# A change to a kernel

A Trainium2 kernel in raw Bass. Each change is traced through the code before it is run; then its result is given, and at the end why.

## The inputs

From the reference program:

~~~python
kernel_name = 'mk_decoder_postln_d1_seqx_r8_eb86b8'
~~~

The reference program's inputs, by name, type and shape:

~~~text
x: float32 [8, 128, 512]
ctx_4096: float32 [8, 128, 512]
mask_1x1xSxS2_ff0: float32 [1, 1, 128, 128]
L0_attn_w_in: float32 [1284, 512]
L0_attn_conv_w: float32 [768, 4]
L0_attn_conv_b: float32 [768]
L0_attn_A_log: float32 [4]
L0_attn_D: float32 [4]
L0_attn_dt_bias: float32 [4]
L0_attn_w_out: float32 [512, 512]
L0_attn_ln1_w: float32 [512]
L0_attn_ln2_w: float32 [512]
L0_attn_gate_w: float32 [1792, 512]
L0_attn_up_w: float32 [1792, 512]
L0_attn_down_w: float32 [512, 1792]
L0_xattn_Wq: float32 [4096, 512]
L0_xattn_Wk: float32 [1024, 512]
L0_xattn_Wv: float32 [1024, 512]
L0_xattn_Wo: float32 [512, 4096]
L0_xattn_q_norm_w: float32 [128]
L0_xattn_k_norm_w: float32 [128]
L0_ffn_router_w: float32 [4, 512]
L0_ffn_A: float32 [4, 16, 512]
L0_ffn_B: float32 [4, 512, 16]
~~~

## The kernel

This version passes the check below. Parts that the changes do not touch are left out, as marked.

~~~python
from contextlib import ExitStack
import concourse.bass as bass
from concourse import mybir
B, L, DM = 8, 128, 512
P = 128
KT = DM // P
HALF = 4
NTOK = HALF * L
NH, DSTATE, DCONV = 4, 128, 4
NCONV = 6
NPIECE = NCONV + NH
INTER = 1792
MLP_IT = INTER // (2 * P)
GROUPS, GH, HD = 8, 4, 128
NE, RANK = 4, 16
# ... lines 16 to 18 left out
def build_program(nc, x, ctx_t, mask, consts, fold_in, chan, rows, w_dt, w_in, w_out, w_gu, w_dn,
# ... lines 20 to 25 left out
    X = mybir.AxisListType.X
    ctx = ExitStack()
    with ctx:
        def sb(where, name, shape, dt=fp32):
            return where.enter_context(nc.sbuf_tensor(name, shape, dt))
        def sem(name):
            return ctx.enter_context(nc.semaphore(name))
        def f32(ap):
            return ap.bitcast(fp32)
        act_hi = sb(ctx, "act_hi", [P, KT, B * L], f32r)
        act_lo = sb(ctx, "act_lo", [P, KT, B * L], f32r)
        res = sb(ctx, "res", [P, B, DM])
# ... lines 38 to 42 left out
        ident, tri_half, strict = cst[:, 0:P], cst[:, P:2 * P], cst[:, 2 * P:3 * P]
# ... lines 44 to 50 left out
        rstd = sb(ctx, "rstd", [P, 48])
        bst = sb(ctx, "bst", [P, 2, 6])
        mv = sb(ctx, "mv", [P, 48, 2])
        with ExitStack() as m:
# ... lines 55 to 61 left out
            dt_sb = sb(m, "dt_sb", [P, B * NH])
# ... lines 63 to 69 left out
            zt = sb(m, "zt", [P, NH, B * L])
# ... lines 71 to 77 left out
        ctx_hi = sb(ctx, "ctx_hi", [P, KT, B * L], f32r)
        ctx_lo = sb(ctx, "ctx_lo", [P, KT, B * L], f32r)
        with ExitStack() as m:
            h_hi = sb(m, "h_hi", [P, 2, B * L], f32r)
            h_lo = sb(m, "h_lo", [P, 2, B * L], f32r)
            sg = sb(m, "sg", [P, 2, NTOK])
            hb = sb(m, "hb", [P, 2, NTOK])
            xre = sb(m, "xre", [P, B, DM])
        with ExitStack() as m:
# ... lines 87 to 103 left out
            ra_sb = sb(m, "ra_sb", [P, KT, NE + NE * RANK])
            bl_sb = sb(m, "bl_sb", [NE * RANK, DM])
            cmp_m = sb(m, "cmp_m", [P, 2, NE, NE])
            lg = sb(m, "lg", [P, B, NE])
            c1 = sb(m, "c1", [P, B, NE, NE])
            c2 = sb(m, "c2", [P, B, NE, NE])
            rank_t = sb(m, "rank_t", [P, B, NE])
            lmax = sb(m, "lmax", [P, B])
            ge = sb(m, "ge", [P, B, NE])
            gsum = sb(m, "gsum", [P, B])
            midt = sb(m, "midt", [NE * RANK, B, P])
            mr = sb(m, "mr", [P, B])
# ... lines 116 to 120 left out
            x2t = sb(m, "x2t", [P, 2, KT, P])
            mid = sb(m, "mid", [P, B, NE, RANK])
        bank = [ctx.enter_context(nc.psum_tensor(f"bank{i}", [P, 512], fp32)) for i in range(8)]
        ld_x = [sem(f"ld_x{b}") for b in range(B)]
# ... lines 125 to 136 left out
        n_ssq, n_var, n_rstd, n_x = sem("n_ssq"), sem("n_var"), sem("n_rstd"), sem("n_x")
        n_t, n_hi, n_lo, n_bn, n_mv = sem("n_t"), sem("n_hi"), sem("n_lo"), sem("n_bn"), sem("n_mv")
# ... lines 139 to 161 left out
        vch = sem("vch")
# ... lines 163 to 165 left out
        qtr_done, qp_done, qs_mm = sem("qtr_done"), sem("qp_done"), sem("qs_mm")
        qv_done, qr_done = sem("qv_done"), sem("qr_done")
        kv_mm, ksq_done, vhi_done, kraw_done = sem("kv_mm"), sem("ksq_done"), sem("vhi_done"), sem("kraw_done")
        kvar_done, kr_done, kn_done = sem("kvar_done"), sem("kr_done"), sem("kn_done")
        kt_mm, kt_ev = sem("kt_mm"), sem("kt_ev")
        s_mm, s_done, max_done, p_exp, p_rec, p_norm = (sem("s_mm"), sem("s_done"), sem("max_done"),
                                                        sem("p_exp"), sem("p_rec"), sem("p_norm"))
        pt_mm, pthi_done, ptlo_done = sem("pt_mm"), sem("pthi_done"), sem("ptlo_done")
        pv_mm, othi_done, otlo_done = sem("pv_mm"), sem("othi_done"), sem("otlo_done")
# ... lines 175 to 181 stand in the diff
        WKV_COL = 0
        WQ_COL = [1024, 1536, 3072, 3584]
        OUT_BANK = [6, 6, 6, 6, 6, 7, 6, 7]
# ... lines 185 to 190 stand in the diff
            return raw_b[:, (p - 4) * 512:(p - 3) * 512] if 4 <= p < 8 else raw_a[:, p % 8 * 512:(p % 8 + 1) * 512]
        @block.sync
        def _(sp_eng):
            def load_x(b):
                sp_eng.dma_start(res[:, b, :], x[b]).then_inc(ld_x[b], 16)
            def load_win(p):
                if p >= 8:
                    sp_eng.wait_ge(win_l, p - 7)
                sp_eng.dma_start(mamba_raw(p), w_in[p]).then_inc(ld_win[p % 8], 16)
# ... lines 200 to 244 left out
            sp_eng.wait_ge(n_x, 16)
# ... lines 246 to 262 left out
            sp_eng.wait_ge(n_x, 24)
            sp_eng.dma_start(mask_sb[:, :], mask).then_inc(ld_small[4], 16)
            sp_eng.dma_start(ra_sb[:, :, :], w_ra).then_inc(ld_lora[0], 16)
            sp_eng.dma_start(bl_sb[:, :], w_b).then_inc(ld_lora[1], 16)
# ... lines 267 to 276 left out
            with sp_eng.Fori(0, GROUPS - 1) as g:
                next_group(g)
            for b in range(B):
                sp_eng.wait_ge(n_x, 33 + b)
                sp_eng.dma_start(out[b], res[:, b, :]).then_inc(st_out, 16)
            sp_eng.wait_ge(st_out, 16 * B)
        @block.tensor
        def _(pe):
            mm = nc.tensor.matmul
            def mm3(o, l_hi, l_lo, r_hi, r_lo, first, last):
                mm(o, l_hi, r_hi, start=first, stop=False)
                mm(o, l_hi, r_lo, start=False, stop=False)
                return mm(o, l_lo, r_hi, start=False, stop=last)
            def norm_t(i, banks):
                pe.wait_ge(n_x, i + 1)
                if i >= 2:
                    pe.wait_ge(n_lo, i - 1)
                for k in range(KT):
                    t = nc.tensor.transpose(banks[i % 2][:, k * P:(k + 1) * P],
                                            xn[:, i % 2, k * P:(k + 1) * P], ident)
                t.then_inc(n_t, 1)
            order = [(n, p) for n in range(2) for p in range(NPIECE)]
            def in_step(f):
                n, p = order[f]
                pe.wait_ge(win_l, p + 1)
                pe.wait_ge(n_lo, 4 * n + 4)
# ... lines 303 to 308 left out
                for k in range(KT):
                    c0 = p * 512 + k * P
                    tok = slice(n * NTOK, (n + 1) * NTOK)
# ... lines 312 to 314 left out
            def dt_step(n):
                pe.wait_ge(dt_w, 2)
                pe.wait_ge(n_lo, 4 * n + 4)
# ... lines 318 to 324 left out
            def dt_turn(n):
                pe.wait_ge(dt_ev, n + 1)
                for j in range(HALF):
                    t = nc.tensor.transpose(bank[6][:, j * NH:(j + 1) * NH], dt_row[:, j * L:(j + 1) * L],
                                            ident[0:NH, 0:NH])
                t.then_inc(dt_t, 1)
            def ssm1(b):
                n, tok = b // HALF, slice(b % HALF * L, (b % HALF + 1) * L)
# ... lines 333 to 335 left out
                nc.tensor.transpose(bank[7][:, 0:P], xbc[:, n, 0, tok], ident).then_inc(xt_mm, 1)
# ... lines 337 to 339 left out
                mm(bank[2][:, :], strict, md[:, b % 2, :, :], start=True, stop=True).then_inc(cum_mm, 1)
                if b >= 2:
                    pe.wait_ge(att_done, b - 1)
                mm(bank[3 + b % 2][:, :], xbc[:, n, 1, tok], xbc[:, n, 2:6, tok], start=True, stop=True).then_inc(sc_mm, 1)
            def ssm2(b):
# ... lines 345 to 348 left out
                mm(bank[5][:, :], xtok[:, b % 2, :], att[:, :, :], start=True, stop=True).then_inc(y_mm, 1)
            def out_step(b):
# ... lines 351 to 354 left out
                elif b:
# ... lines 356 to 428 left out
            def dn_step(c, b):
# ... lines 430 to 434 left out
                elif b >= 2:
                    pe.wait_ge(o_add, 8 + 8 * c + b - 1)
                tok = slice(b * L, (b + 1) * L)
# ... lines 438 to 442 left out
            def kv_step(g, n, j):
# ... lines 444 to 450 left out
                tok = slice((4 * n + j) * L, (4 * n + j + 1) * L)
# ... lines 452 to 456 left out
            def mlp_step(c):
                first, last = (isinstance(c, int) and c == x for x in (0, MLP_IT - 1))
                if first:
                    pe.wait_ge(n_lo, 12)
# ... lines 461 to 465 left out
                if first:
                    pe.wait_ge(n_lo, 16)
                gu_step(c, 0, 1)
                gu_step(c, 1, 1)
                for b in range(B):
                    dn_step(c, b)
                    if last and b >= 3:
# ... lines 473 to 481 left out
            def q_step(g, n, h):
# ... lines 483 to 485 left out
                tok = slice(n * NTOK, (n + 1) * NTOK)
# ... lines 487 to 501 left out
            def qs_step(g, n):
# ... lines 503 to 506 left out
                mm(bank[7][:, 0:GH * 16], fold[:, :], qpart[:, n, :], start=True, stop=True).then_inc(qs_mm, 1)
            def kt_step(g, n):
                pe.wait_ge(kn_done, 2 * g + n + 1)
                wait_bank(g, 5 * n + 4)
                for j in range(HALF):
                    t = nc.tensor.transpose(bank[(5 * n + 4) % 2][:, j * P:(j + 1) * P], kraw[:, j, :], ident)
                t.then_inc(kt_mm, 1)
            def s_step(g, jj):
# ... lines 515 to 518 left out
                if not (isinstance(g, int) and t_i == 0):
                    pe.wait_ge(s_done, t_i)
                tok = slice(j * L, (j + 1) * L)
                for h in range(GH):
                    t = mm(bank[3][:, h * L:(h + 1) * L], q_t[:, n, h, tok], k_t[:, n, tok],
                           start=True, stop=True)
                t.then_inc(s_mm, 1)
            def pt_step(g, jj):
                t_i = 8 * g + jj
                pe.wait_ge(p_norm, t_i + 1)
                if not (isinstance(g, int) and t_i == 0):
                    pe.wait_ge(ptlo_done, t_i)
                for h in range(GH):
                    t = nc.tensor.transpose(bank[4][:, h * L:(h + 1) * L], pb[:, jj % 2, h, :], ident)
                t.then_inc(pt_mm, 1)
            def pv_step(g, jj):
                t_i = 8 * g + jj
                pe.wait_ge(ptlo_done, t_i + 1)
                if not (isinstance(g, int) and t_i == 0):
                    pe.wait_ge(otlo_done, t_i)
# ... lines 539 to 541 left out
            def d_step(g, jj):
                t_i = 8 * g + jj
                pe.wait_ge(otlo_done, t_i + 1)
                if not (isinstance(g, int) and t_i == 0):
                    pe.wait_ge(d_add, t_i)
                for h in range(GH):
                    hs = slice(h * L, (h + 1) * L)
                    c0 = WO_COL[h]
                    if jj == 0:
                        pe.wait_ge(wo_l, 4 * g + h + 1)
                    t = mm3(bank[6][:, :], ot_hi[:, hs], ot_lo[:, hs], w_hi[:, c0:c0 + 512],
                            w_lo[:, c0:c0 + 512], h == 0, h == GH - 1)
                t.then_inc(d_mm, 1)
            def slot(g, jj, lead=True, before=True):
# ... lines 556 to 567 left out
                pt_step(g, jj)
                if before:
                    d_step(*((g, jj - 1) if jj else (g - 1, 7)))
# ... lines 571 to 573 left out
            pe.wait_ge(n_lo, 20)
# ... lines 575 to 579 left out
            pe.wait_ge(n_lo, 24)
            q_step(0, 1, 0)
            pe.wait_ge(o_add, 8 + 8 * MLP_IT)
            pe.wait_ge(ld_small[7], 16)
            qs_step(0, 0)
            s_step(0, 0)
            slot(0, 0, before=False)
            with pe.Fori(0, GROUPS - 1) as g:
                for jj in range(1, 8):
                    slot(g, jj)
                slot(g + 1, 0)
            def lora_in(b):
                if b == 0:
                    pe.wait_ge(ld_lora[0], 16)
                pe.wait_ge(f_x2t, b + 1)
                o = bank[(2, 7)[b // 4]]
                for k in range(KT):
                    t = mm(o[:, b % 4 * RAC:(b % 4 + 1) * RAC], x2t[:, b % 2, k, :], ra_sb[:, k, :],
                           start=(k == 0), stop=(k == KT - 1))
                t.then_inc(ra_mm, 1)
            def f_norm_t(i):
                pe.wait_ge(n_x, i + 1)
                if i >= 26:
                    pe.wait_ge(f_x2t, i - 25)
                for k in range(KT):
                    t = nc.tensor.transpose(tb[i % 2][:, k * P:(k + 1) * P], res[:, i - 24, k * P:(k + 1) * P],
                                            ident)
# ... lines 607 to 638 stand in the diff
                slot(last, jj, lead=False)
            pe.wait_ge(kt_ev, 2 * GROUPS)
            pe.wait_ge(q_ev, 8 * GROUPS)
# ... lines 642 to 661 stand in the diff
            A = nc.scalar.activation
            def square(i):
                if i < 8:
                    act.wait_ge(ld_x[i], 16)
                else:
                    act.wait_ge(o_add, i - 7)
                if i >= 1:
                    act.wait_ge(n_ssq, i)
                A(junk[:, :], res[:, i % 8, :], ACT.Square, accum_out=stat[:, i:i + 1]).then_inc(n_ssq, 1)
            def norm_hi(i, banks):
                act.wait_ge(n_t, i + 1)
                b = i % 8
                A(act_hi[:, :, b * L:(b + 1) * L], banks[i % 2][:, :].rearrange("p (k n) -> p k n", k=KT),
                  ACT.Copy).then_inc(n_hi, 1)
            def win_hi(p):
                act.wait_ge(ld_win[p % 8], 16 * (p // 8 + 1))
                A(w_hi[:, p * 512:(p + 1) * 512], mamba_raw(p), ACT.Copy).then_inc(win_h, 1)
# ... lines 679 to 686 left out
            A(wdt_hi[:, :], wdt_raw[:, :], ACT.Copy).then_inc(dt_w, 1)
# ... lines 688 to 690 left out
            A(a2[:, :], row_sb[:, 2 * DM:2 * DM + NH], ACT.Exp).then_inc(setup_a, 1)
# ... lines 692 to 694 left out
            def in_evac(f):
                n, p = order[f]
                act.wait_ge(in_mm, f + 1)
                if p < NCONV:
# ... lines 699 to 703 left out
                    A(pre[:, q % 2, :, DCONV - 1:], bank[f % 2][:, :].rearrange("p (s n) -> p s n", s=HALF),
# ... lines 705 to 707 left out
                    A(cbuf[:, q % 3, :], bank[f % 2][:, :], ACT.Identity,
                      bias=cw[:, NCONV * DCONV + p:NCONV * DCONV + p + 1],
                      scale=cw[:, p * DCONV + DCONV - 1:p * DCONV + DCONV]).then_inc(conv_ev, 1)
                else:
# ... lines 712 to 714 left out
                    A(th[:, 0, :], bank[f % 2][:, :], ACT.Tanh, scale=0.5).then_inc(z_th, 1)
            def conv_tanh(q):
# ... lines 717 to 719 left out
                A(th[:, 1 + q % 2, :], cbuf[:, q % 3, :], ACT.Tanh).then_inc(conv_th, 1)
            def dt_evac(n):
# ... lines 722 to 724 left out
                A(dt_row[:, :], bank[6][0:NH, :], ACT.Copy).then_inc(dt_ev, 1)
            def dt_exp(n):
                act.wait_ge(dt_a, n + 1)
                A(sp[:, 2, :], sp[:, 1, :], ACT.Exp).then_inc(dt_exp_done, 1)
            def x_evac(b):
# ... lines 730 to 732 left out
                A(xtok[:, b % 2, :], bank[7][:, 0:P], ACT.Copy).then_inc(xt_ev, 1)
            def decay(b):
# ... lines 735 to 739 left out
                for h in range(NH):
                    t = A(em[:, b % 2, h, :], bank[2][:, h * L:(h + 1) * L], ACT.Exp, scale=a2[:, h:h + 1])
                t.then_inc(exp_done, 1)
            def y_split(b):
# ... lines 744 to 746 left out
                A(y_hi[:, b % 4, :, :], yb[:, b % 2, :, :], ACT.Copy).then_inc(yhi_done, 1)
# ... lines 748 to 803 left out
            def wout_hi(k):
# ... lines 805 to 807 left out
                A(w_hi[:, OUT_COL + k * 512:OUT_COL + (k + 1) * 512], raw_b[:, k * 512:(k + 1) * 512],
# ... lines 809 to 824 left out
            def gu_hi(c, i):
# ... lines 826 to 830 left out
                A(w_hi[:, GU_COL + i * 512:GU_COL + (i + 1) * 512], raw_a[:, i * 512:(i + 1) * 512],
# ... lines 832 to 858 left out
            def silu(c, m_i):
# ... lines 860 to 862 left out
                A(sg[:, m_i % 2, :], bank[(2, 4)[m_i % 2]][:, :], ACT.Silu).then_inc(silu_done, 1)
            def h_split(c, m_i):
# ... lines 865 to 868 left out
                A(h_hi[:, k, n * NTOK:(n + 1) * NTOK], hb[:, m_i % 2, :], ACT.Copy).then_inc(hhi_done, 1)
            def ctx_split(i):
                act.wait_ge(ld_ctx[i % 2], 16 * (i // 2 + 1))
                if i == 0:
                    act.wait_ge(o_mm, 8)
                    act.wait_ge(n_x, 16)
                A(ctx_hi[:, i // 2, i % 2 * 512:(i % 2 + 1) * 512],
                  raw_b[:, 1024 + i % 2 * 512:1536 + i % 2 * 512], ACT.Copy).then_inc(cx_h, 1)
            def mlp_step(c):
                first, last = (isinstance(c, int) and c == x for x in (0, MLP_IT - 1))
                for m_i in range(4):
# ... lines 880 to 892 left out
                    if last and m_i == 1:
# ... lines 894 to 897 left out
                if not last:
                    for i in range(4):
                        gu_hi(c + 1, i)
            def wkv_hi(g, i):
# ... lines 902 to 906 left out
                A(w_hi[:, WKV_COL + i * 512:WKV_COL + (i + 1) * 512], raw_b[:, i * 512:(i + 1) * 512],
                  ACT.Copy).then_inc(wkv_h, 1)
            def wq_hi(g, h):
# ... lines 910 to 914 left out
                A(w_hi[:, WQ_COL[h]:WQ_COL[h] + 512], raw_a[:, h * 512:(h + 1) * 512],
                  ACT.Copy).then_inc(wq_h, 1)
            def wo_hi(g, h):
# ... lines 918 to 922 left out
                A(w_hi[:, WO_COL[h]:WO_COL[h] + 512], raw_b[:, h * 512:(h + 1) * 512], ACT.Copy)\
# ... lines 924 to 928 left out
            def q_evac(g, n, h):
# ... lines 930 to 933 left out
                A(q2[:, h % 2, :], bank[(5 * n + h) % 2][:, :], ACT.Square).then_inc(qsq_done, 1)
                if not (isinstance(g, int) and 8 * g + 4 * n < 8):
                    act.wait_ge(s_mm, 8 * g + 4 * n - 4)
                A(q_t[:, n, h, :], bank[(5 * n + h) % 2][:, :], ACT.Copy).then_inc(q_ev, 1)
            def kv_evac(g, n, j):
# ... lines 939 to 944 left out
                A(junk[:, 0:HD], kv_bank(g, n, j)[:, 0:HD], ACT.Square, accum_out=kv[:, 0, j:j + 1])\
# ... lines 946 to 948 left out
                A(v_hi[:, n, j, :], kv_bank(g, n, j)[:, HD:2 * HD], ACT.Copy).then_inc(vhi_done, 1)
            def kt_evac(g, n):
# ... lines 951 to 956 left out
                A(k_t[:, n, :], bank[(5 * n + 4) % 2][:, :], ACT.Copy, scale=qk_w[:, 0:1]).then_inc(kt_ev, 1)
            def softmax_exp(g, jj):
                t_i = 8 * g + jj
                act.wait_ge(max_done, t_i + 1)
                for h in range(GH):
                    t = A(pb[:, jj % 2, h, :], pb[:, jj % 2, h, :], ACT.Exp, bias=nmax[:, jj % 2, h:h + 1],
                          accum_out=psum_[:, jj % 2, h:h + 1])
                t.then_inc(p_exp, 1)
            def pt_evac(g, jj):
# ... lines 966 to 968 left out
                A(pt_hi[:, :], bank[4][:, :], ACT.Copy).then_inc(pthi_done, 1)
            def ot_evac(g, jj):
# ... lines 971 to 973 left out
                A(ot_hi[:, :], bank[5][:, :], ACT.Copy).then_inc(othi_done, 1)
# ... lines 975 to 998 left out
            def res_copy(i):
                act.wait_ge(n_x, i + 1)
                A(res[:, i - 16, :], xn[:, i % 2, :], ACT.Copy).then_inc(res_x, 1)
# ... lines 1002 to 1017 left out
            with act.Fori(0, GROUPS - 1) as g:
                for jj in range(1, 8):
                    slot(g, jj)
                slot(g + 1, 0, refill=False)
            def x2_evac(b):
                act.wait_ge(n_t, 25 + b)
                if b >= 2:
                    act.wait_ge(ra_mm, b - 1)
                A(x2t[:, b % 2, :, :], tb[b % 2][:, :].rearrange("p (k n) -> p k n", k=KT), ACT.Copy)\
                    .then_inc(f_x2t, 1)
# ... lines 1028 to 1065 stand in the diff
            TT = nc.gpsimd.tensor_tensor
            def lo(dst, src, hi, done):
                TT(dst, src, f32(hi), ALU.subtract).then_inc(done, 1)
            def rsqrt(i):
                pool.wait_ge(n_var, i + 1)
                TT(rstd[:, i:i + 1], var[:, i:i + 1], pow_m[:, 0:1], ALU.pow).then_inc(n_rstd, 1)
            def win_rest(p):
                pool.wait_ge(win_h, p + 1)
                s = slice(p * 512, (p + 1) * 512)
                lo(w_lo[:, s], mamba_raw(p), w_hi[:, s], win_l)
# ... lines 1076 to 1084 left out
            TT(diag_d[:, :, :], d2[:, :].unsqueeze(2).to_broadcast([P, NH, L]),
               ident.unsqueeze(1).to_broadcast([P, NH, L]), ALU.mult).then_inc(diag_done, 1)
            TT(qk_w[:, :], chan_sb[:, nq:nq + 1], chan_sb[:, nq + 1:nq + 2], ALU.mult).then_inc(setup_p, 1)
            for p in range(2, 6):
                win_rest(p)
            def decay_in(b):
# ... lines 1091 to 1096 left out
                TT(md[:, b % 2, :, :], dt_sb[:, b * NH:(b + 1) * NH].unsqueeze(2).to_broadcast([P, NH, L]),
                   tri_half.unsqueeze(1).to_broadcast([P, NH, L]), ALU.mult).then_inc(md_done, 1)
            def decay_out(b):
                pool.wait_ge(exp_done, b + 1)
                TT(em[:, b % 2, :, :], em[:, b % 2, :, :], md[:, b % 2, :, :], ALU.mult).then_inc(em_done, 1)
# ... lines 1102 to 1109 left out
            def wout_rest(k):
                pool.wait_ge(wout_h, k + 1)
                s = slice(OUT_COL + k * 512, OUT_COL + (k + 1) * 512)
# ... lines 1113 to 1129 left out
            def gu_rest(c, i):
                pool.wait_ge(gu_h, 4 * c + i + 1)
                s = slice(GU_COL + i * 512, GU_COL + (i + 1) * 512)
                lo(w_lo[:, s], raw_a[:, i * 512:(i + 1) * 512], w_hi[:, s], gu_l)
            def dn_rest(c, i):
                pool.wait_ge(dn_h, 2 * c + i + 1)
                s = slice(DN_COL + i * 512, DN_COL + (i + 1) * 512)
# ... lines 1137 to 1156 left out
            def add_x(b):
                pool.wait_ge(ld_xre[b // HALF], 16)
                pool.wait_ge(n_x, 9 + b)
                TT(res[:, b, :], res[:, b, :], xre[:, b, :], ALU.add).then_inc(x_add, 1)
            def mlp_step(c):
                first, last = (isinstance(c, int) and c == x for x in (0, MLP_IT - 1))
                for m_i in range(4):
                    k, n = m_i % 2, m_i // 2
                    pool.wait_ge(hhi_done, 4 * c + m_i + 1)
                    tok = slice(n * NTOK, (n + 1) * NTOK)
# ... lines 1167 to 1173 left out
                    if last and m_i == 1:
# ... lines 1175 to 1178 left out
                if not last:
                    for i in range(4):
                        gu_rest(c + 1, i)
            def wkv_rest(g, i):
                pool.wait_ge(wkv_h, 2 * g + i + 1)
                s = slice(WKV_COL + i * 512, WKV_COL + (i + 1) * 512)
                lo(w_lo[:, s], raw_b[:, i * 512:(i + 1) * 512], w_hi[:, s], wkv_l)
            def wq_rest(g, h):
                pool.wait_ge(wq_h, 4 * g + h + 1)
                s = slice(WQ_COL[h], WQ_COL[h] + 512)
                lo(w_lo[:, s], raw_a[:, h * 512:(h + 1) * 512], w_hi[:, s], wq_l)
            def wo_rest(g, h):
                pool.wait_ge(wo_h, 4 * g + h + 1)
                s = slice(WO_COL[h], WO_COL[h] + 512)
# ... lines 1193 to 1197 left out
            def q_rsqrt(g, n):
                u = 2 * g + n
                pool.wait_ge(qv_done, u + 1)
                if not (isinstance(g, int) and u < 2):
                    pool.wait_ge(s_done, 4 * u - 4)
                TT(qr[:, 4 * n:4 * n + 4, :].rearrange("p h j -> p (h j)"),
                   qv[:, 4 * n:4 * n + 4, :].rearrange("p h j -> p (h j)"), pow_m[:, 0:4 * HALF], ALU.pow)\
                    .then_inc(qr_done, 1)
            def k_rsqrt(g, n):
# ... lines 1207 to 1209 left out
                TT(kv[:, 2, :], kv[:, 1, :], pow_m[:, 0:HALF], ALU.pow).then_inc(kr_done, 1)
            def p_scale(g, jj):
                pool.wait_ge(p_rec, 8 * g + jj + 1)
                TT(pb[:, jj % 2, :, :], pb[:, jj % 2, :, :],
                   prec[:, jj % 2, :].unsqueeze(2).to_broadcast([P, GH, L]), ALU.mult).then_inc(p_norm, 1)
# ... lines 1215 to 1248 left out
            last = GROUPS - 1
# ... lines 1250 to 1259 left out
        def _(dve):
            V = nc.vector
            TT, STT, TS = V.tensor_tensor, V.scalar_tensor_tensor, V.tensor_scalar
            count = [0]
            def link(ins):
                count[0] += 1
                ins.then_inc(vch, 1)
                dve.wait_ge(vch, count[0])
            def lo(dst, src, hi, done):
                TT(dst, src, f32(hi), ALU.subtract).then_inc(done, 1)
            def rms_var(i):
                dve.wait_ge(n_ssq, i + 1)
                TS(var[:, i:i + 1], stat[:, i:i + 1], 1.0 / DM, EPS, ALU.mult, ALU.add).then_inc(n_var, 1)
            def rms_x(i):
# ... lines 1274 to 1278 left out
                STT(xn[:, i % 2, :], res[:, i % 8, :], rstd[:, i:i + 1],
                    row_sb[:, i // 8 * DM:(i // 8 + 1) * DM], ALU.mult, ALU.mult).then_inc(n_x, 1)
# ... lines 1281 to 1286 left out
            V.memset(pre[:, :, :, :], 0.0).then_inc(setup_v, 1)
            V.memset(pow_m[:, :], -0.5).then_inc(setup_v, 1)
# ... lines 1289 to 1300 left out
            TT(wdt_lo[:, :], wdt_raw[:, :], f32(wdt_hi[:, :]), ALU.subtract).then_inc(dt_w, 1)
            dve.wait_ge(ld_small[2], 16)
            dve.wait_ge(ld_small[5], 16)
            TS(cw[:, :], chan_sb[:, 0:NCONV * DCONV + NCONV], 0.5, None, ALU.mult)
            TS(d2[:, :], row_sb[:, 2 * DM + NH:2 * DM + 2 * NH], 0.5, None, ALU.mult).then_inc(setup_v, 1)
            norm_lo(3, nb)
            dve.wait_ge(setup_a, 1)
            TS(a2[:, :], a2[:, :], -2.0, None, ALU.mult)
            V.tensor_copy(sp[:, 6, 0:NH], row_sb[:, 2 * DM + 2 * NH:2 * DM + 3 * NH]).then_inc(setup_v, 1)
            def conv(q, beside=None):
# ... lines 1311 to 1313 left out
                for k in (2, 1, 0):
                    t = STT(c, pre[:, q % 2, :, k:k + L], cw[:, p * DCONV + k:p * DCONV + k + 1], c,
                            ALU.mult, ALU.add)
                    if k == 0:
                        t.then_inc(conv_c, 1)
                    elif k == 1 and beside:
# ... lines 1320 to 1324 left out
                    else:
                        link(t)
            def conv_silu(q):
                dve.wait_ge(conv_th, q + 1)
                STT(xbc[:, q // NCONV, q % NCONV, :], th[:, 1 + q % 2, :], 1.0, cbuf[:, q % 3, :],
                    ALU.add, ALU.mult).then_inc(conv_out, 1)
            def z_silu(i):
# ... lines 1332 to 1334 left out
                STT(zt[:, h, n * NTOK:(n + 1) * NTOK], th[:, 0, :], 1.0, bank[f % 2][:, :], ALU.add, ALU.mult)\
                    .then_inc(z_out, 1)
            def dt_in(n):
                dve.wait_ge(dt_t, n + 1)
                bias = sp[:, 6, 0:NH].unsqueeze(1).to_broadcast([P, HALF, NH])
                link(TT(sp[:, 0, :].rearrange("p (b h) -> p b h", h=NH),
                        bank[6][:, 0:HALF * NH].rearrange("p (b h) -> p b h", h=NH), bias, ALU.add))
                link(TS(sp[:, 1, :], sp[:, 0, :], 0.0, None, ALU.min))
                link(TS(sp[:, 0, :], sp[:, 0, :], 0.0, None, ALU.max))
                link(TT(sp[:, 3, :], sp[:, 1, :], sp[:, 0, :], ALU.subtract))
                V.tensor_copy(sp[:, 1, :], sp[:, 3, :]).then_inc(dt_a, 1)
            def dt_out(n):
                dve.wait_ge(dt_exp_done, n + 1)
                link(TS(sp[:, 3, :], sp[:, 2, :], 2.0, None, ALU.add))
                link(V.reciprocal(sp[:, 4, :], sp[:, 3, :]))
                link(TT(sp[:, 3, :], sp[:, 2, :], sp[:, 4, :], ALU.mult))
                link(TT(sp[:, 4, :], sp[:, 3, :], sp[:, 3, :], ALU.mult))
                link(TS(sp[:, 5, :], sp[:, 4, :], 2.0 / (2 * ATANH_TERMS + 1), None, ALU.mult))
                for k in range(ATANH_TERMS - 1, 0, -1):
                    link(STT(sp[:, 5, :], sp[:, 5, :], 2.0 / (2 * k + 1), sp[:, 4, :], ALU.add, ALU.mult))
                link(STT(sp[:, 5, :], sp[:, 5, :], 2.0, sp[:, 3, :], ALU.add, ALU.mult))
                TT(dt_sb[:, n * HALF * NH:(n + 1) * HALF * NH], sp[:, 5, :], sp[:, 0, :], ALU.add)\
                    .then_inc(dt_done, 1)
            def att_mul(b):
# ... lines 1359 to 1364 left out
                link(TT(att[:, :, :], em[:, b % 2, :, :], bank[3 + b % 2][:, :].rearrange("p (h n) -> p h n", h=NH),
                        ALU.mult))
                TT(att[:, :, :], att[:, :, :], diag_d[:, :, :], ALU.add).then_inc(att_done, 1)
            def y_out(b):
# ... lines 1369 to 1372 left out
                TT(yb[:, b % 2, :, :], zt[:, :, b * L:(b + 1) * L],
                   bank[5][:, :].rearrange("p (h n) -> p h n", h=NH), ALU.mult).then_inc(y1_done, 1)
            def add_res(i, b, o):
                dve.wait_ge(o_mm, i + 1)
                TT(res[:, b, :], res[:, b, :], bank[o][:, :], ALU.add).then_inc(o_add, 1)
# ... lines 1378 to 1456 left out
            add_res(5, 5, OUT_BANK[5])
            rms_var(13)
            norm_lo(10, tb)
            rms_x(12)
            add_res(6, 6, OUT_BANK[6])
            rms_var(14)
            norm_lo(11, tb)
            rms_x(13)
            add_res(7, 7, OUT_BANK[7])
# ... lines 1466 to 1476 stand in the diff
                TS(var[:, i:i + 1], mv[:, i, 1:2], EPS, None, ALU.add).then_inc(n_var, 1)
            def ln_x(i):
                b = i % 8
                dve.wait_ge(n_rstd, i + 1)
                dve.wait_ge(n_t, i - 1)
                TS(xn[:, i % 2, :], res[:, b, :], mv[:, i, 0:1], rstd[:, i:i + 1], ALU.subtract, ALU.mult)\
                    .then_inc(n_x, 1)
            def ctx_rest(i):
                dve.wait_ge(cx_h, i + 1)
                cs = slice(i % 2 * 512, (i % 2 + 1) * 512)
                lo(ctx_lo[:, i // 2, cs], raw_b[:, 1024 + i % 2 * 512:1536 + i % 2 * 512],
                   ctx_hi[:, i // 2, cs], cx_l)
            def v_rest(g, n, j):
# ... lines 1490 to 1494 left out
                V.tensor_copy(kraw[:, j, :], kv_bank(g, n, j)[:, 0:HD]).then_inc(kraw_done, 1)
            def mlp_step(c):
                first, last = (isinstance(c, int) and c == x for x in (0, MLP_IT - 1))
                for m_i in range(4):
# ... lines 1499 to 1502 left out
                    TT(hb[:, m_i % 2, :], sg[:, m_i % 2, :], bank[(3, 5)[m_i % 2]][:, :], ALU.mult)\
# ... lines 1504 to 1513 left out
                for b in range(B):
# ... lines 1515 to 1520 left out
                    if last:
                        dve.wait_ge(o_add, 9 + 8 * c + b)
                        ln_stats(16 + b)
# ... lines 1524 to 1533 left out
            def k_var(g, n):
# ... lines 1535 to 1537 left out
                TS(kv[:, 1, :], kv[:, 0, :], 1.0 / HD, EPS, ALU.mult, ALU.add).then_inc(kvar_done, 1)
            def k_norm(g, n):
                dve.wait_ge(kr_done, 2 * g + n + 1)
                dve.wait_ge(kraw_done, 8 * g + 4 * n + 4)
                TT(kraw[:, :, :], kraw[:, :, :], kv[:, 2, :].unsqueeze(2).to_broadcast([P, HALF, HD]), ALU.mult)\
                    .then_inc(kn_done, 1)
            def q_part(g, n, h):
# ... lines 1545 to 1548 left out
                V.transpose(q2t[:, :], q2[:, h % 2, :]).then_inc(qtr_done, 1)
                dve.wait_ge(qtr_done, i + 1)
                V.tensor_reduce(qpart[:, n, h * 16:(h + 1) * 16], q2t[:, :].rearrange("p (t d) -> p t d", d=32),
                                X, ALU.add).then_inc(qp_done, 1)
            def q_var(g, n):
# ... lines 1554 to 1557 left out
                for tb in range(4):
                    rows_ = slice(32 * tb, 32 * tb + 32)
                    t = TS(qv[rows_, 4 * n:4 * n + 4, :].rearrange("p h j -> p (h j)"),
                           bank[7][rows_, 0:GH * 16].rearrange("p (c t) -> p c t", t=4)[:, :, tb],
                           HD * EPS, None, ALU.add)
                t.then_inc(qv_done, 1)
            def softmax_max(g, jj):
# ... lines 1565 to 1570 left out
                for h in range(GH):
                    t = STT(pb[:, jj % 2, h, :], bank[3][:, h * L:(h + 1) * L], qr[:, 4 * n + h, j:j + 1],
                            mask_sb[:, :], ALU.mult, ALU.add)
                t.then_inc(s_done, 1)
                dve.wait_ge(s_done, t_i + 1)
                V.tensor_reduce(nmax[:, jj % 2, :], pb[:, jj % 2, :, :], X, ALU.max, negate=True)\
                    .then_inc(max_done, 1)
            def softmax_rec(g, jj):
                dve.wait_ge(p_exp, 8 * g + jj + 1)
                V.reciprocal(prec[:, jj % 2, :], psum_[:, jj % 2, :]).then_inc(p_rec, 1)
            def pt_rest(g, jj):
                dve.wait_ge(pthi_done, 8 * g + jj + 1)
                lo(pt_lo[:, :], bank[4][:, :], pt_hi[:, :], ptlo_done)
            def ot_rest(g, jj):
                dve.wait_ge(othi_done, 8 * g + jj + 1)
                lo(ot_lo[:, :], bank[5][:, :], ot_hi[:, :], otlo_done)
            def add_out(g, jj):
                t_i = 8 * g + jj
                dve.wait_ge(d_mm, t_i + 1)
                TT(res[:, jj, :], res[:, jj, :], bank[6][:, :], ALU.add).then_inc(d_add, 1)
            def slot(g, jj, lead=True, before=True):
# ... lines 1592 to 1596 left out
                if j < 3:
# ... lines 1598 to 1601 left out
                    pt_rest(g, jj)
# ... lines 1603 to 1605 left out
                else:
                    pt_rest(g, jj)
# ... lines 1608 to 1610 left out
                if before:
                    add_out(*((g, jj - 1) if jj else (g - 1, 7)))
                softmax_rec(*turn)
                if j == 2:
                    q_var(pg, pn)
                ot_rest(g, jj)
# ... lines 1617 to 1630 left out
            softmax_rec(0, 0)
            slot(0, 0, before=False)
            with dve.Fori(0, GROUPS - 1) as g:
                for jj in range(1, 8):
                    slot(g, jj)
                slot(g + 1, 0)
            def ln2(i):
                b = i % 8
                dve.wait_ge(n_rstd, i + 1)
                TS(res[:, b, :], res[:, b, :], mv[:, i, 0:1], rstd[:, i:i + 1], ALU.subtract, ALU.mult).then_inc(n_x, 1)
            def last_mean(b):
# ... lines 1642 to 1683 stand in the diff
            link(t)
            for e in range(NE):
                if e:
                    t = V.memset(cmp_m[:, 0, e, 0:e], 1.0)
                if e < NE - 1:
                    t = V.memset(cmp_m[:, 1, e, e + 1:NE], 1.0)
            link(t)
# ... lines 1691 to 1713 stand in the diff
                dve.wait_ge(d_add, 8 * last + b + 1)
                ln_stats(24 + b)
                if b:
                    ln2(23 + b)
# ... lines 1718 to 1741 stand in the diff
           L0_attn_D, L0_attn_dt_bias, L0_attn_w_out, L0_attn_ln1_w, L0_attn_ln2_w, L0_attn_gate_w,
           L0_attn_up_w, L0_attn_down_w, L0_xattn_Wq, L0_xattn_Wk, L0_xattn_Wv, L0_xattn_Wo,
           L0_xattn_q_norm_w, L0_xattn_k_norm_w, L0_ffn_router_w, L0_ffn_A, L0_ffn_B):
    import numpy as np
    import concourse.bacc as bacc
    from concourse.bass_utils import run_bass_kernel_spmd
    a = np.asarray
    def pieces(w, cols):
        n = w.shape[0] // cols
# ... lines 1751 to 1756 left out
    w_q = pieces(L0_xattn_Wq, P).reshape(GROUPS, GH, P, 512).transpose(0, 2, 1, 3).reshape(GROUPS, P, 2048)
    wk, wv = (a(w).reshape(GROUPS, HD, KT, P).transpose(0, 3, 2, 1) for w in (L0_xattn_Wk, L0_xattn_Wv))
    w_o = a(L0_xattn_Wo).T.reshape(GROUPS, GH, HD, DM).transpose(0, 2, 1, 3).reshape(GROUPS, P, 2048)
# ... lines 1760 to 1762 left out
    arrays = {
        "x": a(x),
        "ctx_t": a(ctx_4096).reshape(B * L, KT, P).transpose(1, 2, 0),
# ... lines 1766 to 1779 left out
        "w_kv": np.concatenate([wk, wv], 3).reshape(GROUPS, P, 1024),
        "w_o": w_o,
        "w_ra": np.concatenate([a(L0_ffn_router_w), a(L0_ffn_A).reshape(NE * RANK, DM)], 0)
                  .reshape(NE + NE * RANK, KT, P).transpose(2, 1, 0),
        "w_b": a(L0_ffn_B).transpose(0, 2, 1).reshape(NE * RANK, DM),
# ... lines 1785 to 1793 left out
~~~

## The check

Each version is built for the chip and then run in the instruction-level simulator with its race detector on. The run must end, and the outputs must be finite and agree with the reference within bounds. A version can fail by a data race, a semaphore race, a deadlock, NaN or inf, wrong values, a read of memory that it has not written, or a refusal by the build. The simulator fills memory that was never written with NaN and refuses most reads of bytes that still belong to an earlier tile.

## Change 1, to the kernel above

~~~diff
--- before.py
+++ after.py
@@ -175,7 +175,7 @@
         d_mm, d_add = sem("d_mm"), sem("d_add")
         f_x2t, ra_mm, lg_done, f_exp, mid_done = (sem("f_x2t"), sem("ra_mm"), sem("lg_done"),
                                                   sem("f_exp"), sem("mid_done"))
-        mt_mm, mt_ev, dl_mm, dl_add, mr_done = sem("mt_mm"), sem("mt_ev"), sem("dl_mm"), sem("dl_add"), sem("mr_done")
+        mt_mm, mt_ev, dl_mm, mr_done = sem("mt_mm"), sem("mt_ev"), sem("dl_mm"), sem("mr_done")
         block = ctx.enter_context(nc.Block())
         OUT_COL = 0
         DN_COL, GU_COL = 2048, 3072
@@ -185,6 +185,13 @@
         WQ_SLOT = {1: (0, 1), 3: (2,), 4: (3,)}
         WO_COL = [2048, 2560, 4096, 4608]
         RAC = NE + NE * RANK
+        GATES = [(0, 4), (4, 6), (6, 8)]
+        DL_BANK = [3, 4, 5, 6, 0, 1, 3, 4]
+        def gates_of(b):
+            return 0 if b < 4 else 1 if b < 6 else 2
+        def ra_bank(i):
+            b0, b1 = GATES[i]
+            return bank[(2, 7)[b0 // 4]][:, b0 % 4 * RAC:((b1 - 1) % 4 + 1) * RAC].rearrange("p (b c) -> p b c", c=RAC)
         def kv_bank(g, n, j):
             return bank[2 + j % 2] if isinstance(g, int) and g == n == 0 else bank[2]
         def mamba_raw(p):
@@ -607,32 +614,38 @@
                 t.then_inc(n_t, 1)
             def mt_step(i):
                 pe.wait_ge(mid_done, i + 1)
-                for b in range(4 * i, 4 * i + 4):
-                    t = nc.tensor.transpose(bank[(2, 7)[i]][0:NE * RANK, b % 4 * P:(b % 4 + 1) * P],
+                if i:
+                    pe.wait_ge(mt_ev, i)
+                b0, b1 = GATES[i]
+                for b in range(b0, b1):
+                    t = nc.tensor.transpose(bank[2][0:NE * RANK, (b - b0) * P:(b - b0 + 1) * P],
                                             mid[:, b, :, :].rearrange("p e r -> p (e r)"), ident)
                 t.then_inc(mt_mm, 1)
             def dl_step(b):
+                pe.wait_ge(mt_ev, gates_of(b) + 1)
                 if b == 0:
                     pe.wait_ge(ld_lora[1], 16)
                     pe.wait_ge(s_done, 8 * GROUPS)
                     pe.wait_ge(ptlo_done, 8 * GROUPS)
-                pe.wait_ge(mt_ev, b // 4 + 1)
-                if b >= 2:
-                    pe.wait_ge(dl_add, b - 1)
-                mm(bank[3 + b % 2][:, :], midt[:, b, :], bl_sb[:, :], start=True, stop=True)\
-                    .then_inc(dl_mm, 1)
+                elif b == 2:
+                    pe.wait_ge(otlo_done, 8 * GROUPS)
+                elif b == 3:
+                    pe.wait_ge(d_add, 8 * GROUPS)
+                elif b in (4, 5):
+                    pe.wait_ge(f_x2t, 8)
+                    pe.wait_ge(n_lo, 24)
+                elif b >= 6:
+                    pe.wait_ge(n_x, 33 + b - 6)
+                o = bank[DL_BANK[b]]
+                mm(o[:, :], midt[:, b, :], bl_sb[:, :], start=True, stop=False)
+                mm(o[:, :], ident, res[:, b, :], start=False, stop=True).then_inc(dl_mm, 1)
             def last_slot(jj, fill):
-                if jj == 4:
-                    d_step(last, 3)
                 if jj < 7:
                     s_step(last, jj + 1)
-                pt_step(last, jj)
                 for step, b in fill:
                     step(b)
-                if jj > 4:
-                    d_step(last, jj - 1)
-                if jj == 7:
-                    mt_step(0)
+                pt_step(last, jj)
+                d_step(last, jj - 1)
                 pv_step(last, jj)
             last = GROUPS - 1
             for jj in range(1, 4):
@@ -642,20 +655,22 @@
             pe.wait_ge(qv_done, 2 * GROUPS)
             last_slot(4, ((f_norm_t, 24), (f_norm_t, 25)))
             last_slot(5, ((lora_in, 0), (f_norm_t, 26), (lora_in, 1), (f_norm_t, 27)))
-            last_slot(6, ((lora_in, 2), (lora_in, 3), (f_norm_t, 28)))
-            last_slot(7, ((lora_in, 4), (f_norm_t, 29)))
-            dl_step(0)
+            last_slot(6, ((lora_in, 2), (f_norm_t, 28), (lora_in, 3)))
+            last_slot(7, ((f_norm_t, 29), (lora_in, 4)))
             lora_in(5)
             d_step(last, 7)
-            dl_step(1)
+            mt_step(0)
             f_norm_t(30)
+            dl_step(0)
             lora_in(6)
             f_norm_t(31)
+            dl_step(1)
             lora_in(7)
-            dl_step(2)
-            dl_step(3)
             mt_step(1)
-            for b in range(4, 8):
+            for b in range(2, 5):
+                dl_step(b)
+            mt_step(2)
+            for b in range(5, 8):
                 dl_step(b)
         @block.scalar
         def _(act):
@@ -1028,38 +1043,44 @@
             def last_norm(b):
                 act.wait_ge(n_rstd, 33 + b)
                 act.wait_ge(mr_done, b + 1)
-                A(res[:, b, :], res[:, b, :], ACT.Identity, bias=mr[:, b:b + 1], scale=rstd[:, 32 + b:33 + b])\
+                A(res[:, b, :], bank[DL_BANK[b]][:, :], ACT.Identity, bias=mr[:, b:b + 1],
+                  scale=rstd[:, 32 + b:33 + b])\
                     .then_inc(n_x, 1)
             def gate_exp(i):
                 act.wait_ge(lg_done, i + 1)
-                A(ge[:, 4 * i:4 * i + 4, :], ge[:, 4 * i:4 * i + 4, :], ACT.Exp).then_inc(f_exp, 1)
+                tl = slice(*GATES[i])
+                A(ge[:, tl, :], ge[:, tl, :], ACT.Exp).then_inc(f_exp, 1)
             def mt_evac(i):
                 act.wait_ge(mt_mm, i + 1)
-                A(midt[:, 4 * i:4 * i + 4, :], bank[(2, 7)[i]][0:NE * RANK, :].rearrange("p (b n) -> p b n", b=4),
+                b0, b1 = GATES[i]
+                A(midt[:, b0:b1, :], bank[2][0:NE * RANK, 0:(b1 - b0) * P].rearrange("p (b n) -> p b n", n=P),
                   ACT.Copy).then_inc(mt_ev, 1)
             last = GROUPS - 1
             for jj in range(1, 4):
                 slot(last, jj, lead=False, refill=False)
             def last_slot(jj, tiles):
+                for b in tiles:
+                    x2_evac(b)
                 pt_evac(last, jj)
                 if jj < 7:
                     softmax_exp(last, jj + 1)
-                for b in tiles:
-                    x2_evac(b)
-                if jj == 7:
-                    mt_evac(0)
+                else:
+                    gate_exp(0)
                 ot_evac(last, jj)
             last_slot(4, (0, 1))
             last_slot(5, (2, 3))
             last_slot(6, (4,))
-            gate_exp(0)
             last_slot(7, (5,))
+            mt_evac(0)
             x2_evac(6)
+            gate_exp(1)
             x2_evac(7)
-            gate_exp(1)
+            mt_evac(1)
             last_norm(0)
-            mt_evac(1)
-            for b in range(1, B):
+            gate_exp(2)
+            last_norm(1)
+            mt_evac(2)
+            for b in range(2, B):
                 last_norm(b)
         @block.gpsimd
         def _(pool):
@@ -1466,11 +1487,11 @@
             rms_var(15)
             norm_lo(12, tb)
             rms_x(14)
-            def ln_stats(i):
+            def ln_stats(i, src=None):
                 b = i % 8
                 if i >= 18:
                     dve.wait_ge(n_mv, i - 17)
-                V.bn_stats(bst[:, i % 2, :], res[:, b, :]).then_inc(n_bn, 1)
+                V.bn_stats(bst[:, i % 2, :], res[:, b, :] if src is None else src).then_inc(n_bn, 1)
                 dve.wait_ge(n_bn, i - 15)
                 V.bn_aggr(mv[:, i, :], bst[:, i % 2, :]).then_inc(n_mv, 1)
                 dve.wait_ge(n_mv, i - 15)
@@ -1642,42 +1663,44 @@
                 dve.wait_ge(n_rstd, 33 + b)
                 STT(mr[:, b:b + 1], mv[:, 32 + b, 0:1], -1.0, rstd[:, 32 + b:33 + b], ALU.mult, ALU.mult)\
                     .then_inc(mr_done, 1)
+            def gates_max(i):
+                tl = slice(*GATES[i])
+                nt = GATES[i][1] - GATES[i][0]
+                dve.wait_ge(ra_mm, GATES[i][1])
+                link(V.tensor_copy(lg[:, tl, :], ra_bank(i)[:, :, 0:NE]))
+                link(V.tensor_reduce(lmax[:, tl], lg[:, tl, :], X, ALU.max))
+                TT(ge[:, tl, :], lg[:, tl, :], lmax[:, tl].unsqueeze(2).to_broadcast([P, nt, NE]), ALU.subtract)\
+                    .then_inc(lg_done, 1)
             def gates_rank(i):
-                tl = slice(4 * i, 4 * i + 4)
-                ps = bank[(2, 7)[i]][:, 0:4 * RAC].rearrange("p (b c) -> p b c", b=4)
-                dve.wait_ge(ra_mm, 4 * i + 4)
-                link(V.tensor_copy(lg[:, tl, :], ps[:, :, 0:NE]))
-                own = lg[:, tl, :].unsqueeze(3).to_broadcast([P, 4, NE, NE])
-                other = lg[:, tl, :].unsqueeze(2).to_broadcast([P, 4, NE, NE])
+                tl = slice(*GATES[i])
+                nt = GATES[i][1] - GATES[i][0]
+                own = lg[:, tl, :].unsqueeze(3).to_broadcast([P, nt, NE, NE])
+                other = lg[:, tl, :].unsqueeze(2).to_broadcast([P, nt, NE, NE])
                 TT(c1[:, tl, :, :], other, own, ALU.is_ge)
                 link(TT(c2[:, tl, :, :], other, own, ALU.is_gt))
-                TT(c1[:, tl, :, :], c1[:, tl, :, :], cmp_m[:, 0, :, :].unsqueeze(1).to_broadcast([P, 4, NE, NE]),
+                TT(c1[:, tl, :, :], c1[:, tl, :, :], cmp_m[:, 0, :, :].unsqueeze(1).to_broadcast([P, nt, NE, NE]),
                    ALU.mult)
                 link(TT(c2[:, tl, :, :], c2[:, tl, :, :],
-                        cmp_m[:, 1, :, :].unsqueeze(1).to_broadcast([P, 4, NE, NE]), ALU.mult))
+                        cmp_m[:, 1, :, :].unsqueeze(1).to_broadcast([P, nt, NE, NE]), ALU.mult))
                 link(TT(c1[:, tl, :, :].rearrange("p b e f -> p (b e f)"), c1[:, tl, :, :].rearrange("p b e f -> p (b e f)"),
                         c2[:, tl, :, :].rearrange("p b e f -> p (b e f)"), ALU.add))
-                V.tensor_reduce(rank_t[:, tl, :].rearrange("p b e -> p (b e)"),
-                                c1[:, tl, :, :].rearrange("p b e f -> p (b e) f"), X, ALU.add)
-                link(V.tensor_reduce(lmax[:, tl], lg[:, tl, :], X, ALU.max))
-                TT(ge[:, tl, :], lg[:, tl, :], lmax[:, tl].unsqueeze(2).to_broadcast([P, 4, NE]), ALU.subtract)\
-                    .then_inc(lg_done, 1)
+                link(V.tensor_reduce(rank_t[:, tl, :].rearrange("p b e -> p (b e)"),
+                                     c1[:, tl, :, :].rearrange("p b e f -> p (b e) f"), X, ALU.add))
             def gates_mid(i):
-                tl = slice(4 * i, 4 * i + 4)
-                ps = bank[(2, 7)[i]][:, 0:4 * RAC].rearrange("p (b c) -> p b c", b=4)
+                tl = slice(*GATES[i])
+                nt = GATES[i][1] - GATES[i][0]
                 dve.wait_ge(f_exp, i + 1)
                 fl = ge[:, tl, :].rearrange("p b e -> p (b e)")
                 link(STT(fl, rank_t[:, tl, :].rearrange("p b e -> p (b e)"), 1.5, fl, ALU.is_lt, ALU.mult))
                 link(V.tensor_reduce(gsum[:, tl], ge[:, tl, :], X, ALU.add))
                 link(V.reciprocal(gsum[:, tl], gsum[:, tl]))
                 link(TS(gsum[:, tl], gsum[:, tl], LORA_SCALE, None, ALU.mult))
-                link(TT(ge[:, tl, :], ge[:, tl, :], gsum[:, tl].unsqueeze(2).to_broadcast([P, 4, NE]), ALU.mult))
-                TT(mid[:, tl, :, :], ps[:, :, NE:].rearrange("p b (e r) -> p b e r", e=NE),
-                   ge[:, tl, :].unsqueeze(3).to_broadcast([P, 4, NE, RANK]), ALU.mult).then_inc(mid_done, 1)
-            def add_delta(b):
+                link(TT(ge[:, tl, :], ge[:, tl, :], gsum[:, tl].unsqueeze(2).to_broadcast([P, nt, NE]), ALU.mult))
+                TT(mid[:, tl, :, :], ra_bank(i)[:, :, NE:].rearrange("p b (e r) -> p b e r", e=NE),
+                   ge[:, tl, :].unsqueeze(3).to_broadcast([P, nt, NE, RANK]), ALU.mult).then_inc(mid_done, 1)
+            def out_stats(b):
                 dve.wait_ge(dl_mm, b + 1)
-                TT(res[:, b, :], res[:, b, :], bank[3 + b % 2][:, :], ALU.add).then_inc(dl_add, 1)
-                dve.wait_ge(dl_add, b + 1)
+                ln_stats(32 + b, bank[DL_BANK[b]][:, :])
             for e in range(NE):
                 V.memset(cmp_m[:, 0, e, :], 0.0)
                 t = V.memset(cmp_m[:, 1, e, :], 0.0)
@@ -1691,23 +1714,24 @@
             last = GROUPS - 1
             def last_slot(jj):
                 b = jj - 1
-                if jj == 4:
-                    add_out(last, b)
                 if jj < 7:
                     softmax_max(last, jj + 1)
+                    pt_rest(last, jj)
+                    softmax_rec(last, jj + 1)
+                    add_out(last, b)
+                    dve.wait_ge(d_add, 8 * last + b + 1)
+                    ln_stats(24 + b)
+                    ot_rest(last, jj)
                 else:
+                    pt_rest(last, jj)
+                    gates_max(0)
+                    gates_rank(0)
+                    add_out(last, b)
+                    ot_rest(last, jj)
                     gates_mid(0)
-                pt_rest(last, jj)
-                if jj < 7:
-                    softmax_rec(last, jj + 1)
-                if jj > 4:
-                    add_out(last, b)
-                dve.wait_ge(d_add, 8 * last + b + 1)
-                ln_stats(24 + b)
-                ot_rest(last, jj)
+                    dve.wait_ge(d_add, 8 * last + b + 1)
+                    ln_stats(24 + b)
                 ln2(24 + b)
-                if jj == 6:
-                    gates_rank(0)
             for jj in range(1, 4):
                 slot(last, jj, lead=False)
                 b = jj - 1
@@ -1718,24 +1742,22 @@
             ln2(26)
             for jj in range(4, 8):
                 last_slot(jj)
-            add_delta(0)
             add_out(last, 7)
             dve.wait_ge(d_add, 8 * GROUPS)
             ln_stats(31)
-            ln_stats(32)
+            gates_max(1)
             ln2(31)
-            add_delta(1)
-            ln_stats(33)
+            gates_rank(1)
+            gates_mid(1)
+            out_stats(0)
+            gates_max(2)
             last_mean(0)
-            gates_rank(1)
-            add_delta(2)
-            ln_stats(34)
-            last_mean(1)
-            gates_mid(1)
-            for b in range(3, B):
-                add_delta(b)
-                ln_stats(32 + b)
-                last_mean(b - 1)
+            gates_rank(2)
+            gates_mid(2)
+            for b in range(1, B):
+                out_stats(b)
+                if b > 1:
+                    last_mean(b - 1)
             last_mean(7)
 _OUT = ((B, L, DM), "float32")
 def kernel(x, ctx_4096, mask_1x1xSxS2_ff0, L0_attn_w_in, L0_attn_conv_w, L0_attn_conv_b, L0_attn_A_log,
~~~

### Trace

1. Hunks in order.
- Semaphores: `dl_add` goes away.
- Constants: `GATES` (4, 2 and 2 tiles), `DL_BANK = [3,4,5,6,0,1,3,4]`, `gates_of`, `ra_bank`.
- PE: `mt_step` writes bank 2 only; `dl_step` adds `res` through `ident` in PSUM; the last slots and tail are reordered.
- ACT: `last_norm` reads the delta bank; `gate_exp` and `mt_evac` follow `GATES`; the order changes.
- DVE: `ln_stats` gets `src`; `gates_rank` splits into `gates_max` and `gates_rank`; `add_delta` becomes `out_stats`; slots and tail are reordered.

2. Shapes. RAC = 68. `ra_bank(0)` is bank 2 columns 0:272, `ra_bank(1)` is bank 7 columns 0:136, and `ra_bank(2)` is bank 7 columns 136:272, two tiles of 68. `mt_step` writes at most 4*128 = 512 columns, one bank. Each `mid` transpose gives 64 partitions, as `midt` has. These fit.

3. Are the new operands legal? `mm(o, ident, res[:, b, :], start=False, stop=True)` has the SBUF tile `res` as moving operand, 512 columns, fp32 like the `midt` matmul before it, and `ident` already serves fp32 transposes of `res`. The first matmul has `start=True` over the whole bank, so the second adds. `bn_stats` has one PSUM input, and ACT may read PSUM. Both are legal.

4. Are the `dl_step` banks free? b=0 waits `s_done` 64 (bank 3) and `ptlo_done` 64 (bank 4, also for b=1). b=2 waits `otlo_done` 64 for bank 5; b=3 waits `d_add` 64 for bank 6. b=4 and 5 wait `f_x2t` 8, after every `tb` evacuation, while `q_ev` 64 and `kt_ev` 16 were waited earlier. b=6 waits `n_x` 33, which is `last_norm(0)`, the last reader of bank 3; b=7 waits 34 for bank 4. `last_norm(b)` itself follows `mr_done`, after the statistics of that bank, so ACT and DVE do not read it together. Closed.

5. Is `res[b]` stable when PE reads it? `f_norm_t(24+b)` waited `n_x` 25+b, the `ln2` write. For b=0 and 1 those stand in slot 4; `f_norm_t(31)` waits 32 before the later steps. `last_norm(b)` overwrites `res[b]` only after `dl_mm` b+1 through `out_stats`. The store waits `n_x` 33+b. Closed.

6. Does the slot order deadlock? Slot 4: `f_norm_t(24)`, `(25)` need `n_x` 25 and 26, issued in DVE's slots 2 and 3. ACT's `x2_evac(0)`, `(1)` need `n_t` 25 and 26, both before `pt_step(4)`. Slot 5: `lora_in(0)`, `f_norm_t(26)` (`f_x2t` 1), `lora_in(1)`, `f_norm_t(27)` (`n_x` 28, end of DVE slot 4). ACT needs `ra_mm` 1 and 2. Slot 6: `lora_in(2)`, `f_norm_t(28)` with `n_x` 29, `lora_in(3)`. Slot 7: `f_norm_t(29)` with `n_x` 30, then `lora_in(4)`; `gate_exp(0)` needs `lg_done` 1 from `gates_max(0)`, after `pt_rest`. `ot_evac(7)` follows, and `gates_mid(0)` waits `f_exp` 1. No cycle.

7. Tail. PE `mt_step(0)` needs `mid_done` 1. `f_norm_t(30)` needs `n_x` 31, and `dl_step(0)` needs `mt_ev` 1. `lora_in(6)` needs `f_x2t` 7, from `x2_evac(6)`. `f_norm_t(31)` needs `n_x` 32, after `gates_max(1)` whose `ra_mm` 6 is met by `lora_in(5)`. ACT's `gate_exp(1)` needs `lg_done` 2, then `x2_evac(7)` frees `lora_in(7)`. DVE's `gates_mid(1)` has `f_exp` 2; `out_stats(0)` has `dl_mm` 1; `gates_max(2)` has `ra_mm` 8. `last_norm(1)` needs `last_mean(1)`, after `out_stats(2)`, whose `dl_step(2)` needs `mt_ev` 2, issued before it. `mt_evac(2)` then gives `mt_ev` 3 for `dl_step(6)`. `dl_step(5)` needs only `mt_ev` 2. No cycle.

8. Bank 2 between gates and `mt_step`. `gates_mid(0)` is the last reader of `ra_bank(0)`, and `mid_done` 1 stands before `mt_step(0)`. `mt_ev` i guards the next `mt_step`. Closed.

9. Bank 7 between gates and `lora_in`. Before, `gates_rank(1)` waited `ra_mm` 8, so PE had no write left in bank 7 except `mt_step(1)` after `mid_done` 2. Now `gates_max(1)` waits `dve.wait_ge(ra_mm, GATES[i][1])`, that is 6, and copies bank 7 columns 0:136. `lora_in(6)` writes bank 7 columns 136:204. Is anything between them? `lora_in(6)` waits only `f_x2t` 7, from `x2_evac(6)`. That needs `n_t` 31 and `ra_mm` 5. The PE items ahead of it wait `mid_done` 1, `n_x` 31 and `mt_ev` 1, all produced before `gates_max(1)`. In the other direction `gates_max(1)` does not wait for `ra_mm` 7. The two are unordered.

10. The second pair: `gates_mid(1)` reads `ra_bank(1)[:, :, NE:]` from bank 7 after `gates_rank(1)`. `lora_in(7)` writes columns 204:272 after `f_x2t` 8. `x2_evac(7)` follows `gate_exp(1)`, which orders it behind `gates_max(1)` only. `mid_done` 2 is waited in `mt_step(1)`, which PE issues after `lora_in(7)`. So this write also has no order with the read.

11. Do disjoint columns help? The Trainium skill's PSUM page says a TensorE write and a VectorE read of one bank and 32-partition quadrant at once raise a collision whatever the address, and that guarding must be by bank and quadrant, not by address. Both sides cover all 128 partitions. The stored values of tiles 4 and 5 are not altered by `start=True`, which clears bits and not data, so wrong values are not the direct result in terms of bytes.

12. DVE links. `gates_max` links the `lg` copy and the `lmax` reduce before their readers; `gates_rank` now links its reduce, which `gates_mid` reads. `ge` passes through `lg_done` and `f_exp`. `bst` is guarded by `n_mv`. `n_x` goes from DVE (32) to ACT (33) behind `n_rstd` 33, which follows `out_stats(0)`, later than `ln2(31)`. Closed.

13. Weighing. Deadlock, bytes, operands and numbers close. The open finding is bank 7: `gates_max(1)` and `gates_mid(1)` against `lora_in(6)`, and `gates_mid(1)` against `lora_in(7)`. It is certain as a missing order, while an actual overlap depends on timing, and the byte ranges are disjoint. The forecast is a PSUM bank conflict reported as a data race; a pass remains possible if only bytes or real overlaps count.

Verdict before the run: it fails with a data race (chance of passing: 37 in 100).

### Result

The version failed with a data race.

~~~text
PsumBankConflict: PSUM bank conflict (core 0): DVE READ(bank7) and the earlier PE WRITE(bank7) both use PSUM bank 7, partitions 0-31, and nothing orders them: the earlier instruction is PE instruction #4654 and engine DVE is only synchronized with PE instructions through #4640.
Prior Instruction I-2600 :  PE Matmult out=[dt.float32@bank7_set+136:[[512, 128], [1, 68]]] in=[dt.float32@ra_sb_set+204:[[272, 128], [1, 68]], dt.float32@x2t_set+384:[[1024, 128], [1, 128]]] start_tensor_calc=False stop_tensor_calc=True tile_size=(128, 128) tile_position=(0, 0)  update:S[ra_mm]++1
Current Instruction I-5410 : DVE TensorCopy wait:S[ra_mm]>=6 out=[dt.float32@lg_set+16:[[32, 128], [1, 8]]] in=[dt.float32@bank7_set:[[512, 128], [68, 2], [1, 4]]]  update:S[vch]++1
~~~

## Trying a fix

Steps 9 and 10 found this fault: DVE's `gates_max(1)` copy, waiting `ra_mm` 6, reads bank 7 while the `lora_in(6)` matmul, PE instruction #4654 at `bank7_set+136`, is unordered. A repair must hold both later writes behind `gates_mid(1)`, whose last read gives `mid_done` 2.

~~~diff
--- before.py
+++ after.py
@@ -600,4 +600,6 @@
                     pe.wait_ge(ld_lora[0], 16)
                 pe.wait_ge(f_x2t, b + 1)
+                if b == 6:
+                    pe.wait_ge(mid_done, 2)
                 o = bank[(2, 7)[b // 4]]
                 for k in range(KT):
~~~

`mid_done` 2 follows both reads of tiles 4 and 5, and PE order carries the wait to `lora_in(7)`. The new risk is a cycle: `gates_mid(1)` needs `ra_mm` 6, `n_x` 32 work and `f_exp` 2, the last behind `x2_evac(6)`; all of these rest on PE items before `lora_in(6)`. `gates_max(2)` waits `ra_mm` 8, so the other direction is ordered. A hidden second fault in the reordered tail is the remaining risk. Chance of passing: 87 in 100.

The patched version passed the check.

The pass confirms that holding `lora_in(6)` behind `mid_done` 2 orders the reported accesses, and queue order carries the wait to `lora_in(7)`; the patched version was not run on a chip. This cures the fault. The try's "must" is too strict: by the code, `gates_max(1)` could instead wait for `ra_mm` 7, with only `lora_in(7)` held behind `mid_done` 2; that form was not run. The patch gives up PE overlap with `gates_mid(1)`: `f_norm_t(31)` and `dl_step(1)` also stand behind the new wait without needing it, and could be placed before `lora_in(6)`.

## Why change 1 failed

The deciding rule is from the Trainium skill's PSUM page: accesses of two engines to one bank and quadrant must be kept apart by a semaphore, whatever the columns. Before the change, the wait for `ra_mm` 8 put both reads of the second group after the last `lora_in` write to that bank. A chip would be harmed where the accesses overlap: the page measures error 1004 and wrong read data. Whether they overlap in time here was not run.

The trace in hindsight. The trace's forecast was right, and steps 9 and 11 decided it.

Step 7 is false in "`dl_step(2)` needs `mt_ev` 2": `gates_of(2) + 1` is 1. The absence of a cycle still holds.

Step 9 is false in "all produced before `gates_max(1)`": `mt_ev` 1 comes from `mt_evac(0)` on ACT, and nothing orders it before `gates_max(1)`; the race finding stands. Its "copies bank 7 columns 0:136" is also too wide: the copy takes `[:, :, 0:NE]`, columns 0:4 and 68:72.

Step 4 on banks 0 and 1 rests on `tb`, whose definition is left out.

The failing run settles step 13's doubt: disjoint bytes do not excuse the missing order. Step 10's second pair is real by the code, but the message does not name it. The patched version orders both pairs with one wait, so no run tested the second alone.

To carry over. When a consumer of several results packed in one PSUM bank is split so that it starts after fewer of them, check that the producer's remaining writes to that bank, in the quadrants read, are ordered against every read of each part, even at disjoint columns.
